# A change to a kernel

A Trainium2 kernel in Tile for eight cores. Each change is traced through the code before it is run; then its result is given, and at the end why.

## The reference

~~~python
import numpy as np
import jax
import jax.numpy as jnp
def _softmax(x, axis=-1):
    return jax.nn.softmax(x, axis=axis)
def _gelu(x):
    return jax.nn.gelu(x, approximate=True)
def _silu(x):
    return jax.nn.silu(x)
def _sigmoid(x):
    return jax.nn.sigmoid(x)
def _layernorm(x, axis=-1, eps=1e-05):
    m = jnp.mean(x, axis=axis, keepdims=True)
    v = jnp.var(x, axis=axis, keepdims=True)
    return (x - m) / jnp.sqrt(v + eps)
def _scatter_add(tgt, idx, src, axis=0):
    return tgt.at[idx].add(src)
def _segment_sum(src, seg, n):
    return jax.ops.segment_sum(src, seg, n)
kernel_name = 'mk_perceiver_d1_seqx_r2_ac9f15'
def setup_float32(seed: int=0):
    np.random.seed(seed)
    _w = jnp.asarray
    def _rec_inputs():
        import jax
        import jax.numpy as jnp
        _rk = jax.random.key(0)
        x = -7.109e-05 + 0.9999 * jax.random.normal(jax.random.fold_in(_rk, 1), (1, 256, 2048), jnp.float32)
        _lenS = 256 - jax.random.randint(jax.random.fold_in(_rk, 7), (1,), 0, max(1, 256 // 4) + 1, jnp.int32)
        _lenS2 = 25088 - jax.random.randint(jax.random.fold_in(_rk, 8), (1,), 0, max(1, 25088 // 4) + 1, jnp.int32)
        _ctx_4096P = jax.random.normal(jax.random.fold_in(_rk, 11), (1, 16, 2048), jnp.float32)
        _ctx_4096c = jax.random.dirichlet(jax.random.fold_in(_rk, 511), 0.3 * jnp.ones((16,), jnp.float32), (1, 25088))
        _ctx_4096t = jnp.einsum('bsk,bkd->bsd', _ctx_4096c, _ctx_4096P)
        _ctx_4096t = _ctx_4096t * jax.lax.rsqrt(jnp.mean(jnp.square(_ctx_4096t)) + 1e-12) * 0.953939
        ctx_4096 = -0.00010331 + 0.999899 * (_ctx_4096t + 0.3 * jax.random.normal(jax.random.fold_in(_rk, 611), (1, 25088, 2048), jnp.float32))
        return (x, ctx_4096)
    x, ctx_4096 = _rec_inputs()
    def _L0_xattn_setup():
        import jax, jax.numpy as jnp
        import numpy as np
        key = jax.random.key(0)
        k1, k2 = jax.random.split(key)
        B, Lq, Lk, D = (16, 512, 1024, 2048)
        query = jax.random.normal(k1, (B, Lq, D), dtype=jnp.float32)
        key_t = jax.random.normal(k2, (B, Lk, D), dtype=jnp.float32)
        return {'query': query, 'key': key_t}
    _L0_xattn_all = _L0_xattn_setup()
    _L0_xattn_in = {k: v for k, v in _L0_xattn_all.items() if k in ()}
    del _L0_xattn_all
    def _L0_attn_setup():
        import jax, jax.numpy as jnp
        import numpy as np
        EMB = 2048
        HEADS = 32
        SCALE = 4
        D = EMB // HEADS
        HKV = HEADS // SCALE
        B, S = (2, 1024)
        key = jax.random.key(0)
        ks = jax.random.split(key, 7)
        std = 0.02
        return {'x': jax.random.normal(ks[0], (B, S, EMB), jnp.float32), 'Wq': jax.random.normal(ks[1], (EMB, D, HEADS), jnp.float32) * std, 'bq': jnp.zeros((D, HEADS), jnp.float32), 'Wk': jax.random.normal(ks[2], (EMB, D, HKV), jnp.float32) * std, 'bk': jnp.zeros((D, HKV), jnp.float32), 'Wv': jax.random.normal(ks[3], (EMB, D, HKV), jnp.float32) * std, 'bv': jnp.zeros((D, HKV), jnp.float32)}
    _L0_attn_all = _L0_attn_setup()
    _L0_attn_in = {k: v for k, v in _L0_attn_all.items() if k in ('Wq', 'bq', 'Wk', 'bk', 'Wv', 'bv')}
    del _L0_attn_all
    def _L0_ffn_setup():
        import jax, jax.numpy as jnp
        import numpy as np
        BATCH, TOK, DIM, OUT = (4, 1024, 2048, 2048)
        E, R, TOP_K = (8, 16, 2)
        SCALING = 16.0 / R
        key = jax.random.key(0)
        ks = jax.random.split(key, 6)
        return {'x': jax.random.normal(ks[0], (BATCH, TOK, DIM), dtype=jnp.float32), 'W_base': jax.random.normal(ks[1], (OUT, DIM), dtype=jnp.float32) / np.sqrt(DIM), 'b_base': jax.random.normal(ks[2], (OUT,), dtype=jnp.float32) * 0.01, 'W_gate': jax.random.normal(ks[3], (E, DIM), dtype=jnp.float32) * 0.01, 'A': jax.random.normal(ks[4], (E, R, DIM), dtype=jnp.float32) / np.sqrt(DIM), 'B': jax.random.normal(ks[5], (OUT, OUT // OUT * R * 0 + R), dtype=jnp.float32)[None].repeat(E, 0) * 0.0 + jax.random.normal(ks[5], (E, OUT, R), dtype=jnp.float32) * 0.02}
    _L0_ffn_all = _L0_ffn_setup()
    _L0_ffn_in = {k: v for k, v in _L0_ffn_all.items() if k in ('W_base', 'b_base', 'W_gate', 'A', 'B')}
    del _L0_ffn_all
    return {'x': x, 'ctx_4096': ctx_4096, 'L0_attn_Wq': _L0_attn_in['Wq'], 'L0_attn_bq': _L0_attn_in['bq'], 'L0_attn_Wk': _L0_attn_in['Wk'], 'L0_attn_bk': _L0_attn_in['bk'], 'L0_attn_Wv': _L0_attn_in['Wv'], 'L0_attn_bv': _L0_attn_in['bv'], 'L0_ffn_W_base': _L0_ffn_in['W_base'], 'L0_ffn_b_base': _L0_ffn_in['b_base'], 'L0_ffn_W_gate': _L0_ffn_in['W_gate'], 'L0_ffn_A': _L0_ffn_in['A'], 'L0_ffn_B': _L0_ffn_in['B']}
def reference_float32(x, ctx_4096, L0_attn_Wq, L0_attn_bq, L0_attn_Wk, L0_attn_bk, L0_attn_Wv, L0_attn_bv, L0_ffn_W_base, L0_ffn_b_base, L0_ffn_W_gate, L0_ffn_A, L0_ffn_B):
    import jax
    import jax.numpy as jnp
    def _L0_xattn_ref(query, key):
        import jax, jax.numpy as jnp
        import numpy as np
        a = jnp.einsum('bqd,bkd->bqk', query, key)
        e = jax.nn.softmax(a, axis=-1)
        c = jnp.einsum('bqk,bkd->bqd', e, key)
        return c
    def _L0_attn_ref(x, Wq, bq, Wk, bk, Wv, bv):
        import jax, jax.numpy as jnp
        import numpy as np
        EMB = 2048
        HEADS = 32
        SCALE = 4
        D = EMB // HEADS
        HKV = HEADS // SCALE
        B, S = (2, 1024)
        q = jnp.einsum('bse,edh->bsdh', x, Wq) + bq
        k = jnp.einsum('bse,edh->bsdh', x, Wk) + bk
        v = jnp.einsum('bse,edh->bsdh', x, Wv) + bv
        k = jnp.repeat(k, SCALE, axis=-1)
        v = jnp.repeat(v, SCALE, axis=-1)
        scores = jnp.einsum('bsdh,bseh->bsde', q, k) / np.float32(np.sqrt(D))
        attn = jax.nn.softmax(scores, axis=-1)
        out = jnp.einsum('bsde,bseh->bsdh', attn, v)
        return out.reshape(x.shape[:-1] + (EMB,))
    def _L0_ffn_ref(x, W_base, b_base, W_gate, A, B):
        import jax, jax.numpy as jnp
        import numpy as np
        BATCH, TOK, DIM, OUT = (4, 1024, 2048, 2048)
        E, R, TOP_K = (8, 16, 2)
        SCALING = 16.0 / R
        result = jnp.einsum('bnd,od->bno', x, W_base) + b_base
        logits = jnp.einsum('bnd,ed->bne', x, W_gate)
        probs = jax.nn.softmax(logits.astype(jnp.float32), axis=-1)
        top_p, top_i = jax.lax.top_k(probs, TOP_K)
        top_p = top_p / jnp.sum(top_p, axis=-1, keepdims=True)
        top_p = top_p.astype(x.dtype)
        route_w = jnp.sum(jax.nn.one_hot(top_i, E, dtype=x.dtype) * top_p[..., None], axis=-2)
        h = jnp.einsum('bnd,erd->bner', x, A)
        hw = h * route_w[..., None]
        delta = jnp.einsum('bner,eor->bno', hw, B)
        return result + delta * SCALING
    x = x + _L0_xattn_ref(_layernorm(x, axis=-1), ctx_4096)
    x = x + _L0_attn_ref(_layernorm(x, axis=-1), L0_attn_Wq, L0_attn_bq, L0_attn_Wk, L0_attn_bk, L0_attn_Wv, L0_attn_bv)
    x = x + _L0_ffn_ref(_layernorm(x, axis=-1), L0_ffn_W_base, L0_ffn_b_base, L0_ffn_W_gate, L0_ffn_A, L0_ffn_B)
    return x
_drawn_inputs = setup_float32
def setup_float32(seed=0):
    import zlib
    import numpy as np
    out = dict(_drawn_inputs(seed))
    spreads = {'L0_attn_bq': (0.0, 0.8), 'L0_attn_bk': (0.0, 0.8), 'L0_attn_bv': (0.0, 0.8)}
    factors = {'L0_ffn_b_base': 8.0}
    for name, (base, spread) in spreads.items():
        noise = np.random.default_rng([zlib.crc32(name.encode()), seed]).standard_normal(out[name].shape)
        drawn = base * np.exp(spread * noise) if base else spread * noise
        out[name] = jnp.asarray(drawn.astype(out[name].dtype))
    for name, factor in factors.items():
        out[name] = (out[name] * factor).astype(out[name].dtype)
    return out
def setup_inputs():
    return {k: jnp.asarray(v).astype(jnp.bfloat16) for k, v in setup_float32(0).items()}
def reference(**inputs):
    out = reference_float32(**{k: v.astype(jnp.float32) for k, v in inputs.items()})
    return jax.tree.map(lambda v: v.astype(jnp.bfloat16), out)
~~~

## The kernel

This version passes the check below. Parts that the changes do not touch are left out, as marked.

~~~python
import concourse.bass as bass
import concourse.tile as tile
from concourse import mybir
bf = mybir.dt.bfloat16
f32 = mybir.dt.float32
u32 = mybir.dt.uint32
AF = mybir.ActivationFunctionType
ALU = mybir.AluOpType
AX = mybir.AxisListType
G8 = [list(range(8))]
ALL = ("core_a", "core_b", "hbm")
def input_shard_spec():
    return {
        "ctx_4096": (None, ALL, None),
        "L0_attn_Wq": (ALL, None, None),
        "L0_ffn_W_base": (ALL, None),
        "L0_ffn_b_base": (ALL,),
        "L0_ffn_B": (None, ALL, None),
    }
CT = 4096
T0 = 25 * CT
T1 = T0 + 9 * CT
QT = T1 + 8 * CT
P0O = QT + 32768
CONST = P0O + 4352
WC = 392
def kernel(tc, ins, outs):
# ... lines 28 to 35 left out
    wqs_loc = nc.dram_tensor("wqs_loc", [128, 1024], bf)
    wqs_all = nc.dram_tensor("wqs_all", [1024, 1024], bf)
    with tc.sbuf_pool(name="big", bufs=1) as sp, tc.psum_pool(name="ps", bufs=1) as pp, tc.manual_schedule(engines={mybir.EngineType.Activation, mybir.EngineType.Pool, mybir.EngineType.SP, mybir.EngineType.DVE, mybir.EngineType.PE}):
        cnt = [0]
        def st(shape, dt, off):
            cnt[0] += 1
            return sp.tile(shape, dt, name=f"s{cnt[0]}", offset=off)
        def pt(shape, dt, bank):
            cnt[0] += 1
            return pp.tile(shape, dt, name=f"p{cnt[0]}", offset=bank * 2048)
        coff = [CONST]
        def const(shape, dt):
            n = 1
            for s in shape[1:]:
                n *= s
            nb = n * mybir.dt.size(dt)
            o = coff[0]
            coff[0] += (nb + 31) // 32 * 32
            return st(shape, dt, o)
        ident = const([128, 128], bf)
# ... lines 56 to 76 left out
        def load_ctx(t):
            ct[t] = st([128, 2048], bf, t * CT)
            if t < 24:
                nc.sync.dma_start(out=ct[t][:], in_=ctx[0, t * 128:(t + 1) * 128, :])
            else:
                nc.sync.dma_start(out=ct[t][0:64, :], in_=ctx[0, 3072:3136, :])
        xo = st([32, 2048], bf, 17 * CT)
        sel = const([128, 16], bf)
# ... lines 85 to 90 left out
        nc.sync.dma_start(out=xo[:], in_=x[0, bass.ds(pid * 32, 32), :])
        nc.sync.dma_start(out=sel[:], in_=ident[:, bass.ds(pid * 16, 16)])
        for t in range(8, 17):
            load_ctx(t)
        def own_x_T(bank):
            ps = pt([128, 16, 32], bf, bank)
            for t in range(16):
                nc.tensor.transpose(ps[:, t, :], xo[:].rearrange("p (m t) -> p t m", t=16)[:, t], ident[0:32, 0:32])
            nc.scalar.copy(xmT[:], ps[:])
        def rsqrt(y, v, hv, a):
            i32 = mybir.dt.int32
            n = y.shape[1]
            nc.vector.tensor_scalar(out=y.bitcast(i32), in0=v.bitcast(i32), scalar1=-0.5, scalar2=float(0x5F3759DF), op0=ALU.mult, op1=ALU.add)
            nc.vector.tensor_scalar(out=hv, in0=v, scalar1=-0.5, scalar2=None, op0=ALU.mult)
            for _ in range(3):
                for c in range(n):
                    k = slice(c, c + 1)
                    nc.vector.scalar_tensor_tensor(out=a[:, k], in0=y[:, k], scalar=hv[:, k], in1=y[:, k], op0=ALU.mult, op1=ALU.mult)
                nc.vector.scalar_tensor_tensor(out=y, in0=a, scalar=1.5, in1=y, op0=ALU.add, op1=ALU.mult)
        qT = st([128, 2, 64, 128], bf, QT)
        def x_center(h):
            scr = st([128, 2048], bf, (22 + h) * CT)
            a, b = (1024, 2048)
            s = xst[:, h]
            nc.vector.reduce_sum(out=s[:, 0:1], in_=xt[h][:, 0:a], axis=AX.X)
            nc.scalar.activation(out=scr[:, a:b], in_=xt[h][:, a:b], func=AF.Copy, accum_out=s[:, 1:2])
            nc.vector.tensor_tensor(out=s[:, 2:3], in0=s[:, 0:1], in1=s[:, 1:2], op=ALU.add)
            nc.vector.tensor_scalar(out=s[:, 2:3], in0=s[:, 2:3], scalar1=1.0 / 2048, scalar2=None, op0=ALU.mult)
            nc.vector.tensor_scalar(out=xt[h][:], in0=xt[h][:], scalar1=s[:, 2:3], scalar2=None, op0=ALU.subtract)
            xT = st([128, 1024], f32, (20 + h) * CT)
            nc.vector.transpose(xT[:], xt[h][:].bitcast(f32))
            return xT, scr
        def x_var(h, scr):
            s = xst[:, h]
            nc.scalar.activation(out=scr[:], in_=xt[h][:], func=AF.Square, accum_out=s[:, 3:4])
        def x_rstd(h):
            s = xst[:, h]
            nc.vector.tensor_scalar(out=s[:, 4:5], in0=s[:, 3:4], scalar1=1.0 / 2048, scalar2=1e-5, op0=ALU.mult, op1=ALU.add)
            rsqrt(s[:, 6:7], s[:, 4:5], s[:, 0:1], s[:, 1:2])
            nc.vector.tensor_scalar(out=s[:, 7:8], in0=s[:, 6:7], scalar1=-1.0, scalar2=None, op0=ALU.mult)
        def q_round(h, c, xT, bank, n_dve):
            ps = pt([128, 4, 512], f32, bank)
            xb = xT[:].bitcast(bf)
# ... lines 134 to 145 left out
        T = [None] * 3
        P = [None] * 3
        poff = [P0O, T0 + 8 * CT, T1]
        def do_T(b, k):
            if T[b] is None:
                T[b] = st([128, len(blocks[b]), 2048], bf, toff[b])
            t = blocks[b][k]
            n = 64 if t == 24 else 128
            nc.vector.transpose(T[b][0:n, k, :].bitcast(f32), ct[t][0:n, :].bitcast(f32))
# ... lines 155 to 191 left out
        def tail_sum(h):
            nc.vector.tensor_tensor(out=la[:, h, 0:1], in0=la[:, h, 0:1], in1=sm[:, h, 15:16], op=ALU.add)
# ... lines 194 to 212 left out
        def prep_wq():
            wq = st([128, 2, 2048], bf, T1 + CT)
            qt = [st([128, 512], f32, T1 + 3 * CT + i * 2048) for i in range(2)]
            ws = st([128, 1024], bf, T1 + 7 * CT + 2048)
            for c in range(2):
                nc.sync.dma_start(out=wq[:, c], in_=Wq.rearrange("(p a) d h -> a p (d h)", a=2)[c])
            for c in range(2):
                v = wq[:, c].rearrange("p (x r) -> p x r", r=4)
                for k in range(2):
                    nc.gpsimd.tensor_tensor(out=qt[k][:], in0=v[:, :, 2 * k], in1=v[:, :, 2 * k + 1], op=ALU.add)
                nc.gpsimd.tensor_tensor(out=ws[:, c * 512:(c + 1) * 512], in0=qt[0][:], in1=qt[1][:], op=ALU.add)
            return ws
# ... lines 225 to 270 left out
        PT = st([128, 25, 256], bf, T1 + CT)
        dgs = st([128, 2, 2, 128], bf, T1 + CT + 12800)
        def alphas(h):
            nc.scalar.activation(out=al[:, h, 0:2], in_=mr[:, h, 0:2], func=AF.Exp, bias=sm[:, h, 3:4], scale=xst[:, h, 6:7])
            for b in range(2):
                nc.vector.tensor_scalar(out=dgs[:, h, b], in0=ident[:], scalar1=al[:, h, b:b + 1], scalar2=None, op0=ALU.mult)
            nc.vector.tensor_tensor(out=sm[:, h, 8:10], in0=la[:, h, 0:2], in1=al[:, h, 0:2], op=ALU.mult)
            nc.vector.tensor_tensor(out=sm[:, h, 8:9], in0=sm[:, h, 8:9], in1=sm[:, h, 9:10], op=ALU.add)
            nc.vector.tensor_tensor(out=mlx[:, h, 1:2], in0=sm[:, h, 8:9], in1=la[:, h, 2:3], op=ALU.add)
            nc.vector.tensor_scalar(out=mlx[:, h, 0:1], in0=sm[:, h, 3:4], scalar1=-1.0, scalar2=None, op0=ALU.mult)
# ... lines 281 to 296 left out
        with tc.collective(replica_groups=G8, shared_outs=[wqs_all[:]], sems=1) as cc:
            inc = cc.remote_dma_broadcast_einops(wqs_all[:].rearrange("a b -> (a b)"), wqs_loc[:].rearrange("a b -> (a b)"),
                                                 remote_sem=cc.sems[0], repeat="R c -> S (R c)")
            cc.wait_inc(cc.sems[0], inc, acquire=[wqs_all[:]])
        qk(2, 1, 24, 43)
        for k in range(7):
# ... lines 303 to 307 left out
        with tc.collective(replica_groups=G8, shared_outs=[mla[:]], sems=1) as cc:
            inc = cc.remote_dma_broadcast_einops(mla[:], mlx[:].rearrange("p h k -> p (h k)"), remote_sem=cc.sems[0],
                                                 repeat="R p f -> S p R f")
            cc.wait_inc(cc.sems[0], inc, acquire=[mla[:]])
        ct_t = [ct[blocks[b][k]] for (b, k) in order]
        acc = {}
        def pv(t, lo, hi, n0=0, n1=25):
            if t not in acc:
                acc[t] = pt([128, 256], f32, t % 4)
            for n in range(n0, n1):
                m = 64 if n == 24 else 128
                nc.tensor.matmul(acc[t][:, lo:hi], lhsT=ct_t[n][0:m].rearrange("k (m t) -> k t m", t=16)[:, t],
                                 rhs=PT[0:m, n, lo:hi], start=(n == 0), stop=(n == 24))
# ... lines 321 to 328 left out
        mo = [P0O + 512]
        def misc(shape, dt):
            n = mybir.dt.size(dt)
            for v in shape[1:]:
                n *= v
            o = mo[0]
            mo[0] += (n + 31) // 32 * 32
            assert mo[0] <= CONST
            return st(shape, dt, o)
# ... lines 338 to 342 left out
        maskf = misc([128, 32], f32)
# ... lines 344 to 346 left out
        ones1 = misc([1, 128], bf)
# ... lines 348 to 356 left out
        nc.vector.reciprocal(out=gs[:, :, 19], in_=gs[:, :, 18])
# ... lines 358 to 365 left out
        W = st([128, 3, 16, 512], bf, T1 + CT + 12800)
        bo = [T0]
        def phb(shape, dt, at=None):
            n = mybir.dt.size(dt)
            for v in shape[1:]:
                n *= v
            o = bo[0] if at is None else at
            if at is None:
                bo[0] += (n + 31) // 32 * 32
                assert bo[0] <= T1 + CT
            return st(shape, dt, o)
        recvs = [phb([128, 3, 8, 32], bf) for _ in range(5)] + [phb([128, 1, 8, 32], bf)]
        xs = phb([128, 2, 32], f32)
        def recv(t):
            return recvs[t // 3][:, t % 3]
        x1all = phb([128, 16, 8, 32], bf)
        G = phb([128, 256], f32)
        x12 = phb([128, 16, 2, 32], f32)
        x1b = phb([128, 16, 32], bf)
        SG = bo[0]
# ... lines 386 to 407 left out
        def wsums(t):
            if t not in (4, 7, 10, 13):
                return
            c = (t - 4) // 3
            src = wbn[:, c] if c < 3 else gn[:]
            o = fs[c] = phb([128 if c < 3 else 8, 5, 128], bf, T0 + 1536 * c)
            with nc.allow_low_precision(reason="sums of 4 and 16 bf16 weights, accumulated in fp32"):
                nc.vector.tensor_reduce(out=o[:, 0:4], in_=src.rearrange("p (m g r) -> p g m r", g=4, r=4), axis=AX.X, op=ALU.add)
                nc.vector.tensor_reduce(out=o[:, 4], in_=o[:, 0:4].rearrange("p g m -> p m g"), axis=AX.X, op=ALU.add)
        stp = pt([128, 2, 32], f32, 5)
        def evac(t):
            nc.vector.tensor_tensor(out=send[t % 3][:].rearrange("p s t -> p (s t)"), in0=acc[t][:], in1=G[:], op=ALU.mult)
        def combine(t):
            a = x12[:, t, 0]
            nc.vector.tensor_reduce(out=a, in_=recv(t).rearrange("p r t -> p t r"), axis=AX.X, op=ALU.add)
            nc.vector.tensor_tensor(out=a, in0=a, in1=xmT[:, t], op=ALU.add)
            if t == 15:
                nc.vector.tensor_tensor(out=x12[:, t, 1], in0=a, in1=a, op=ALU.mult)
            nc.scalar.copy(x1b[:, t], a)
            if t < 15:
                nc.scalar.activation(out=x12[:, t, 1], in_=a, func=AF.Square)
        def accum(t):
            if t == 1:
                nc.vector.tensor_tensor(out=xs[:], in0=x12[:, 0], in1=x12[:, 1], op=ALU.add)
            elif t > 1:
                nc.vector.tensor_tensor(out=xs[:], in0=xs[:], in1=x12[:, t], op=ALU.add)
        def stats(src, first):
            nc.tensor.matmul(stp[:].rearrange("p a t -> p (a t)"), lhsT=ones[:], rhs=src.rearrange("p a t -> p (a t)"),
                             start=first, stop=not first)
        pj = pt([128, 3, 2, 64], f32, 6)
        cs = pt([128, 3, 2, 64], f32, 7)
        def proj(dst, src, t):
            for cg in range(4):
                nc.tensor.matmul(dst[32 * cg:32 * cg + 32], lhsT=src,
                                 rhs=W[:, :, t].rearrange("p s (d g) -> p s g d", g=8)[:, :, 2 * cg:2 * cg + 2],
                                 start=(t == 0), stop=(t == 15), tile_position=(0, 32 * cg))
        def bc_x1(cc, t, sem):
            return cc.remote_dma_broadcast_einops(x1all[:, t], x1b[:, t], remote_sem=sem, repeat="R p t -> S p R t")
        with tc.collective(replica_groups=G8, shared_outs=[r[:] for r in recvs] + [x1all[:]], sems=18) as cc:
            agi = 0
            for t in range(16):
# ... lines 449 to 451 left out
                inc = cc.remote_dma_broadcast_einops(recv(t), send[t % 3][:], remote_sem=cc.sems[t],
                                                     rearrange="R p S f -> S p R f")
                cc.wait_inc(cc.sems[t], inc, acquire=[recv(t)])
                if t >= 1:
                    combine(t - 1)
# ... lines 457 to 462 left out
            combine(15)
            cc.wait_inc(cc.sems[16], agi, acquire=[x1all[:, 0:15]])
            inc = bc_x1(cc, 15, cc.sems[17])
            cc.wait_inc(cc.sems[17], inc, acquire=[x1all[:, 15:16]])
        for t in range(13):
            proj(cs, onesb[:], t)
# ... lines 469 to 474 left out
        fo = [0]
        def tmp(shape, dt):
            n = mybir.dt.size(dt)
            for v in shape[1:]:
                n *= v
            o = fo[0]
            fo[0] += (n + 31) // 32 * 32
            assert fo[0] <= T0
            return st(shape, dt, o)
        bbr = tmp([1, 256], bf)
        nc.sync.dma_start(out=bbr[:], in_=bb.rearrange("(o f) -> o f", o=1))
        wt = tmp([128, 16, WC], bf)
        wsum = tmp([128, 6, WC], bf)
        bt = tmp([128, 256], bf)
        def ffn_T(k):
            ps = pt([128, 2, WC], bf, (4, 5, 7)[k % 3])
            n = 2 if k < 10 else 1
            for i in range(n):
                t = 2 * k + i
                for c in range(3):
                    src = wbn[:, c].rearrange("p (m t) -> p t m", t=16)[:, t] if k < 8 else fs[c][:, t - 16]
                    nc.tensor.transpose(ps[:, i, c * 128:(c + 1) * 128], src, ident[:])
                src = gn[:].rearrange("p (m t) -> p t m", t=16)[:, t] if k < 8 else fs[3][:, t - 16]
                nc.tensor.transpose(ps[:, i, 384:392], src, ident[0:8, 0:8])
            o = wt[:, 2 * k:2 * k + n] if k < 8 else wsum[:, 2 * k - 16:2 * k - 16 + n]
            nc.scalar.copy(o, ps[:, 0:n])
        st1 = tmp([128, 2, 32], f32)
        s1 = tmp([128, 8], f32)
# ... lines 503 to 513 left out
        QK = tmp([128, 2, 2, 64], bf)
        Vd = tmp([128, 2, 2, 64], bf)
        def fix(a, b):
            nc.vector.scalar_tensor_tensor(out=yf[:, a:b], in0=csb[:, a:b], scalar=s1[:, 2:3], in1=pj[:, a:b], op0=ALU.mult, op1=ALU.add)
            nc.vector.scalar_tensor_tensor(out=QK[:] if a == 0 else Vd[:, :, 0], in0=yf[:, a:b] if a == 0 else yf[:, 2],
                                           scalar=s1[:, 5:6], in1=biasB[:, a:b] if a == 0 else biasB[:, 2],
                                           op0=ALU.mult, op1=ALU.add)
        Qm = tmp([128, 2, 32, 64], bf)
        def qmask(t0, t1, eng):
            if eng is nc.scalar:
                for t in range(t0, t1):
                    eng.activation(out=Qm[:, :, t], in_=QK[:, 0], func=AF.Copy, scale=maskf[:, t:t + 1])
            else:
                n = t1 - t0
                eng.tensor_tensor(out=Qm[:, :, t0:t1], in0=QK[:, 0].unsqueeze(2).to_broadcast([128, 2, n, 64]),
                                  in1=mask[:, t0:t1].unsqueeze(1).unsqueeze(3).to_broadcast([128, 2, n, 64]), op=ALU.mult)
        fix(0, 2)
        qmask(0, 8, nc.vector)
        qmask(8, 15, nc.scalar)
        qmask(15, 23, nc.gpsimd)
        qmask(23, 32, nc.vector)
        fix(2, 3)
        nc.vector.tensor_scalar(out=st2[:], in0=stp[:], scalar1=16.0, scalar2=None, op0=ALU.mult)
        for k in range(6):
            ffn_T(k)
        VT1 = tmp([128, 9, 32], bf)
        nc.gpsimd.memset(VT1[:, 8], 1.0)
        nc.scalar.copy(Vd[:, :, 1], Vd[:, :, 0])
        S = [pt([128, 8, 64], f32, 2), pt([128, 8, 64], f32, 3)]
        smx = tmp([128, 16], f32)
        Sx = tmp([128, 16, 64], f32)
        Pa = tmp([128, 16, 64], bf)
        PTm = tmp([128, 8, 256], bf)
        def scores(c):
            for pr in range(8):
                for g in range(2):
                    p = 8 * c + pr
                    nc.tensor.matmul(S[c][:, pr], lhsT=Qm[:, g, 2 * p:2 * p + 2].rearrange("p t d -> p (t d)"), rhs=QK[:, 1, g],
                                     start=(g == 0), stop=(g == 1))
        def smax(c):
            r = slice(8 * c, 8 * c + 8)
            nc.vector.tensor_reduce(out=smx[:, r], in_=S[c][:], axis=AX.X, op=ALU.max)
            nc.vector.tensor_tensor(out=Sx[:, r], in0=S[c][:], in1=smx[:, r].unsqueeze(2).to_broadcast([128, 8, 64]), op=ALU.subtract)
            nc.scalar.activation(out=Pa[:, r], in_=Sx[:, r], func=AF.Exp, scale=0.125)
        def p_trans(k):
            ps = pt([128, 2, 256], f32, k)
            for i in range(2):
                q = 2 * k + i
                nc.tensor.matmul(ps[:, i].rearrange("p (m u) -> p m u", u=2), lhsT=Pa[:, 2 * q:2 * q + 2].rearrange("p a e -> p (a e)"),
                                 rhs=ident[:].unsqueeze(2).to_broadcast([128, 128, 2]), start=True, stop=True)
            if k % 2:
                nc.vector.tensor_copy(PTm[:, 2 * k:2 * k + 2], ps[:])
            else:
                nc.scalar.copy(PTm[:, 2 * k:2 * k + 2], ps[:])
        fa = pt([128, 2, 256], f32, 4)
        fh = pt([128, 2, 136], f32, 7)
        def ffn_a(lhs, rhs, first):
            for h in range(2):
                nc.tensor.matmul(fa[:, h], lhsT=lhs[:, 4 * h:4 * h + 4].rearrange("p r t -> p (r t)"), rhs=rhs[:, 0:256],
                                 start=first and h == 0, stop=False)
        def ffn_h(lhs, rhs, first, last):
            for h in range(2):
                nc.tensor.matmul(fh[:, h], lhsT=lhs[:, 4 * h:4 * h + 4].rearrange("p r t -> p (r t)"), rhs=rhs[:, 256:392],
                                 start=first and h == 0, stop=last and h == 1)
        def ffn_x(t0, t1):
            for t in range(t0, t1):
                ffn_a(x1all[:, t], wt[:, t], t == 0)
                ffn_h(x1all[:, t], wt[:, t], t == 0, False)
        scores(0)
        scores(1)
        vps = pt([128, 2, 128], bf, 6)
        for g in range(2):
            nc.tensor.transpose(vps[:, g], Vd[:, g].rearrange("p u e -> p (u e)"), ident[:])
        smax(0)
        for k in (6, 7):
            ffn_T(k)
        smax(1)
        for k in (8, 9, 10):
            ffn_T(k)
        p_trans(0)
        p_trans(1)
        nc.vector.tensor_copy(VT1[:, 0:8].rearrange("p (c g) t -> p g c t", g=2), vps[:].rearrange("p g (c t) -> p g c t", t=32))
        bps = pt([128, 256], bf, 6)
        for c in range(2):
            nc.tensor.transpose(bps[:, c * 128:(c + 1) * 128], bn[:, c].rearrange("p e r -> p (e r)"), ident[:])
        ffn_x(0, 2)
        p_trans(2)
        p_trans(3)
        nc.scalar.copy(bt[:], bps[:])
        ffn_x(2, 4)
        O = [pt([128, 16, 9], f32, 0), pt([128, 16, 9], f32, 1)]
        for q in range(8):
            for t2 in range(2):
                for hf in range(2):
                    nc.tensor.matmul(O[hf][:, 2 * q + t2], lhsT=PTm[64 * hf:64 * hf + 64, q, t2 * 128:t2 * 128 + 128],
                                     rhs=VT1[64 * hf:64 * hf + 64, :, 4 * q + 2 * hf + t2], start=True, stop=True)
        rec = tmp([128, 2, 16], f32)
        Oa = tmp([128, 2, 16, 4], f32)
        us = tmp([128, 4, 2, 32], f32)
        Ob = tmp([128, 4, 32], f32)
        pay = tmp([128, 4, 32], bf)
        pst = tmp([128, 2, 32], f32)
        Oall = tmp([128, 4, 8, 32], bf)
        sall = tmp([128, 2, 8, 32], f32)
        nm = tmp([128, 8, 32], bf)
        xr = tmp([128, 4, 32], f32)
        nc.gpsimd.tensor_tensor(out=xr[:], in0=x12[:, 0:16:4, 0], in1=x12[:, 1:16:4, 0], op=ALU.add)
        for k in (2, 3):
            nc.gpsimd.tensor_tensor(out=xr[:], in0=xr[:], in1=x12[:, k:16:4, 0], op=ALU.add)
        nc.gpsimd.tensor_scalar(out=xr[:], in0=xr[:], scalar1=2.0, scalar2=None, op0=ALU.mult)
        for hf in range(2):
            nc.vector.reciprocal(out=rec[:, hf], in_=O[hf][:, :, 8])
        for hf in range(2):
            nc.vector.tensor_scalar(out=Oa[:, hf], in0=O[hf][:, :, 0:4], scalar1=hm[:, 0:1], scalar2=None, op0=ALU.mult)
        for hf in range(2):
            nc.vector.scalar_tensor_tensor(out=Oa[:, hf], in0=O[hf][:, :, 4:8], scalar=hm[:, 1:2], in1=Oa[:, hf], op0=ALU.mult, op1=ALU.add)
        for hf in range(2):
            nc.vector.tensor_tensor(out=Ob[:].rearrange("p g (q f u) -> p f g q u", q=8, f=2)[:, hf],
                                    in0=Oa[:, hf].rearrange("p (q u) g -> p g q u", u=2),
                                    in1=rec[:, hf].rearrange("p (q u) -> p q u", u=2).unsqueeze(1).to_broadcast([128, 4, 8, 2]), op=ALU.mult)
        nc.vector.tensor_copy(pay[:], Ob[:])
        nc.vector.scalar_tensor_tensor(out=us[:, :, 1], in0=Ob[:], scalar=4.0, in1=xr[:], op0=ALU.mult, op1=ALU.add)
        nc.scalar.mul(us[:, :, 0], Ob[:], 4.0)
        nc.vector.tensor_tensor(out=us[:, :, 1], in0=us[:, :, 1], in1=Ob[:], op=ALU.mult)
        sp2 = pt([128, 2, 32], f32, 5)
        nc.tensor.matmul(sp2[:].rearrange("p a t -> p (a t)"), lhsT=ones[:], rhs=st2[:].rearrange("p a t -> p (a t)"), start=True, stop=False)
        ffn_x(4, 9)
        for k in range(4):
            nc.tensor.matmul(sp2[:].rearrange("p a t -> p (a t)"), lhsT=ones[:], rhs=us[:, k].rearrange("p a t -> p (a t)"),
                             start=False, stop=(k == 3))
        m2 = tmp([128, 32], f32)
        nc.vector.tensor_scalar(out=pst[:, 0], in0=sp2[:, 0], scalar1=-1.0, scalar2=None, op0=ALU.mult)
        nc.vector.tensor_tensor(out=m2[:], in0=pst[:, 0], in1=pst[:, 0], op=ALU.mult)
        nc.vector.scalar_tensor_tensor(out=pst[:, 1], in0=sp2[:, 1], scalar=1e-5, in1=m2[:], op0=ALU.add, op1=ALU.subtract)
        with tc.collective(replica_groups=G8, shared_outs=[Oall[:], sall[:]], sems=2) as cc:
            inc = cc.remote_dma_broadcast_einops(Oall[:], pay[:], remote_sem=cc.sems[0], repeat="R p g t -> S p g R t")
            cc.wait_inc(cc.sems[0], inc, acquire=[Oall[:]])
            inc = cc.remote_dma_broadcast_einops(sall[:], pst[:], remote_sem=cc.sems[1], repeat="R p g t -> S p g R t")
            cc.wait_inc(cc.sems[1], inc, acquire=[sall[:]])
        ffn_x(9, 16)
        rp = pt([128, 2, 256], f32, 6)
        for h in range(2):
            nc.tensor.matmul(rp[:, h], lhsT=ones1[:], rhs=bbr[:], start=(h == 0), stop=False)
            for t in range(16):
                nc.tensor.matmul(rp[:, h].rearrange("p (m t) -> p t m", t=16)[:, t],
                                 lhsT=x1all[:, t, 4 * h:4 * h + 4].rearrange("p r t -> p (r t)"), rhs=sel[:], start=False, stop=False)
        for g in range(4):
            ffn_h(Oall[:, g], wsum[:, g], False, False)
        for g in range(4):
            ffn_a(Oall[:, g], wsum[:, g], False)
        nc.vector.tensor_copy(nm[:], sall[:, 0])
        rsp = pt([128, 2], f32, 2)
        for h in range(2):
            nc.tensor.matmul(rsp[:, h:h + 1], lhsT=sall[0:1, 1, 4 * h:4 * h + 4].rearrange("p r t -> p (r t)"), rhs=maskf[0:1, 0:1],
                             start=True, stop=True)
        ffn_h(nm[:], wsum[:, 4], False, True)
        ffn_a(nm[:], wsum[:, 4], False)
        for h in range(2):
            for g in range(4):
                nc.tensor.matmul(rp[:, h].rearrange("p (m g r) -> p g m r", g=4, r=4)[:, g],
                                 lhsT=Oall[:, g, 4 * h:4 * h + 4].rearrange("p r t -> p (r t)"),
                                 rhs=sel[:].unsqueeze(2).to_broadcast([128, 16, 4]), start=False, stop=(g == 3 and h == 1))
        rsw = tmp([128, 4, 2], f32)
        rs2 = rsw[:, 3]
        rsd = tmp([128, 2, 256], f32)
        io = tmp([128, 8], f32)
        for e in range(8):
            nc.gpsimd.memset(io[:, e:e + 1], float(e))
        nc.vector.tensor_copy(rsw[:, 0], rsp[:])
        rsqrt(rs2, rsw[:, 0], rsw[:, 1], rsw[:, 2])
        ga = tmp([128, 2, 16], f32)
        gi = tmp([128, 2, 8], u32)
        gx = tmp([128, 2, 2], f32)
        gr = tmp([128, 2, 2, 8], f32)
        gd = tmp([128, 8, 2], f32)
        nc.vector.tensor_copy(ga[:, :, 0:8], fh[:, :, 128:136])
        for h in range(2):
            nc.vector.max(out=ga[:, h, 8:16], in_=ga[:, h, 0:8])
        nc.vector.tensor_tensor(out=gd[:, 0], in0=ga[:, :, 9], in1=ga[:, :, 8], op=ALU.subtract)
        for h in range(2):
            nc.scalar.activation(out=gd[:, 2, h:h + 1], in_=gd[:, 0, h:h + 1], func=AF.Exp, scale=rs2[:, h:h + 1])
        for h in range(2):
            nc.vector.max_index(out=gi[:, h], in_max=ga[:, h, 8:16], in_values=ga[:, h, 0:8])
        nc.vector.tensor_copy(gx[:], gi[:, :, 0:2])
        nc.scalar.copy(rsd[:], rp[:])
        for h in range(2):
            nc.vector.tensor_scalar(out=gr[:, h, 0], in0=io[:], scalar1=gx[:, h, 0:1], scalar2=None, op0=ALU.is_equal)
            nc.vector.tensor_scalar(out=gr[:, h, 1], in0=io[:], scalar1=gx[:, h, 1:2], scalar2=gd[:, 2, h:h + 1], op0=ALU.is_equal, op1=ALU.mult)
        nc.vector.tensor_scalar(out=gd[:, 3], in0=gd[:, 2], scalar1=1.0, scalar2=None, op0=ALU.add)
        nc.vector.tensor_tensor(out=gr[:, :, 0], in0=gr[:, :, 0], in1=gr[:, :, 1], op=ALU.add)
        nc.vector.reciprocal(out=gd[:, 4], in_=gd[:, 3])
        hw = tmp([128, 2, 8, 16], bf)
        hwT = tmp([128, 2, 128], bf)
        hwp = pt([128, 2, 128], bf, 3)
        fin = [tmp([128, 256], bf) for _ in range(2)]
        og = [tmp([128, 8, 256], bf) for _ in range(2)]
        for h in range(2):
            nc.vector.scalar_tensor_tensor(out=hw[:, h], in0=fh[:, h, 0:128].rearrange("p (e r) -> p e r", r=16), scalar=gd[:, 4, h:h + 1],
                                           in1=gr[:, h, 0].unsqueeze(2).to_broadcast([128, 8, 16]), op0=ALU.mult, op1=ALU.mult)
        for h in range(2):
            nc.tensor.transpose(hwp[:, h], hw[:, h].rearrange("p e r -> p (e r)"), ident[:])
        nc.scalar.copy(hwT[:, 0], hwp[:, 0])
        nc.vector.tensor_copy(hwT[:, 1], hwp[:, 1])
        for h in range(2):
            nc.tensor.matmul(fa[:, h], lhsT=hwT[:, h], rhs=bt[:], start=False, stop=(h == 1))
        with tc.collective(replica_groups=G8, shared_outs=[og[0][:], og[1][:]], sems=2) as cc:
            for h in range(2):
                nc.vector.scalar_tensor_tensor(out=fin[h][:], in0=fa[:, h], scalar=rs2[:, h:h + 1], in1=rsd[:, h], op0=ALU.mult, op1=ALU.add)
                inc = cc.remote_dma_broadcast_einops(og[h][:], fin[h][:], remote_sem=cc.sems[h], repeat="R p f -> S p R f")
                cc.wait_inc(cc.sems[h], inc, acquire=[og[h][:]])
        for h in range(2):
            nc.sync.dma_start(out=out[0, 128 * h:128 * h + 128, :], in_=og[h][:].rearrange("p r f -> p (r f)"))
~~~

## The check

Each version is built for the chip and then run in the instruction-level simulator with its race detector on. The run must end, and the outputs must be finite and agree with the reference within bounds. A version can fail by a data race, a semaphore race, a deadlock, NaN or inf, wrong values, a read of memory that it has not written, or a refusal by the build. The simulator fills memory that was never written with NaN and refuses most reads of bytes that still belong to an earlier tile. Tile gives a tile its slot at its first write; tiles of one tag take their slots in the order in which the code first writes them, while other ready work may be reordered; a deadlock over slots is found when the kernel is built.

## Change 1, to the kernel above

~~~diff
--- before.py
+++ after.py
@@ -97,16 +97,18 @@
             for t in range(16):
                 nc.tensor.transpose(ps[:, t, :], xo[:].rearrange("p (m t) -> p t m", t=16)[:, t], ident[0:32, 0:32])
             nc.scalar.copy(xmT[:], ps[:])
-        def rsqrt(y, v, hv, a):
+        def rsqrt(y, v, a, u):
             i32 = mybir.dt.int32
-            n = y.shape[1]
+            cols = [slice(c, c + 1) for c in range(y.shape[1])]
             nc.vector.tensor_scalar(out=y.bitcast(i32), in0=v.bitcast(i32), scalar1=-0.5, scalar2=float(0x5F3759DF), op0=ALU.mult, op1=ALU.add)
-            nc.vector.tensor_scalar(out=hv, in0=v, scalar1=-0.5, scalar2=None, op0=ALU.mult)
-            for _ in range(3):
-                for c in range(n):
-                    k = slice(c, c + 1)
-                    nc.vector.scalar_tensor_tensor(out=a[:, k], in0=y[:, k], scalar=hv[:, k], in1=y[:, k], op0=ALU.mult, op1=ALU.mult)
-                nc.vector.scalar_tensor_tensor(out=y, in0=a, scalar=1.5, in1=y, op0=ALU.add, op1=ALU.mult)
+            for k in cols:
+                nc.vector.scalar_tensor_tensor(out=a[:, k], in0=y[:, k], scalar=v[:, k], in1=y[:, k], op0=ALU.mult, op1=ALU.mult)
+            nc.vector.scalar_tensor_tensor(out=y, in0=a, scalar=-3.0, in1=y, op0=ALU.add, op1=ALU.mult)
+            for k in cols:
+                nc.vector.scalar_tensor_tensor(out=a[:, k], in0=y[:, k], scalar=v[:, k], in1=y[:, k], op0=ALU.mult, op1=ALU.mult)
+            nc.vector.tensor_scalar(out=y, in0=y, scalar1=-0.01171875, scalar2=None, op0=ALU.mult)
+            nc.vector.scalar_tensor_tensor(out=u, in0=a, scalar=-40.0 / 3, in1=a, op0=ALU.add, op1=ALU.mult)
+            nc.vector.scalar_tensor_tensor(out=y, in0=u, scalar=80.0, in1=y, op0=ALU.add, op1=ALU.mult)
         qT = st([128, 2, 64, 128], bf, QT)
         def x_center(h):
             scr = st([128, 2048], bf, (22 + h) * CT)
@@ -486,8 +488,8 @@
         wt = tmp([128, 16, WC], bf)
         wsum = tmp([128, 6, WC], bf)
         bt = tmp([128, 256], bf)
-        def ffn_T(k):
-            ps = pt([128, 2, WC], bf, (4, 5, 7)[k % 3])
+        def ffn_T(k, bank):
+            ps = pt([128, 2, WC], bf, bank)
             n = 2 if k < 10 else 1
             for i in range(n):
                 t = 2 * k + i
@@ -529,16 +531,13 @@
                                   in1=mask[:, t0:t1].unsqueeze(1).unsqueeze(3).to_broadcast([128, 2, n, 64]), op=ALU.mult)
         fix(0, 2)
         qmask(0, 8, nc.vector)
-        qmask(8, 15, nc.scalar)
-        qmask(15, 23, nc.gpsimd)
-        qmask(23, 32, nc.vector)
+        qmask(21, 32, nc.gpsimd)
+        qmask(8, 21, nc.vector)
         fix(2, 3)
+        nc.gpsimd.tensor_copy(Vd[:, :, 1], Vd[:, :, 0])
         nc.vector.tensor_scalar(out=st2[:], in0=stp[:], scalar1=16.0, scalar2=None, op0=ALU.mult)
-        for k in range(6):
-            ffn_T(k)
         VT1 = tmp([128, 9, 32], bf)
         nc.gpsimd.memset(VT1[:, 8], 1.0)
-        nc.scalar.copy(Vd[:, :, 1], Vd[:, :, 0])
         S = [pt([128, 8, 64], f32, 2), pt([128, 8, 64], f32, 3)]
         smx = tmp([128, 16], f32)
         Sx = tmp([128, 16, 64], f32)
@@ -561,58 +560,59 @@
                 q = 2 * k + i
                 nc.tensor.matmul(ps[:, i].rearrange("p (m u) -> p m u", u=2), lhsT=Pa[:, 2 * q:2 * q + 2].rearrange("p a e -> p (a e)"),
                                  rhs=ident[:].unsqueeze(2).to_broadcast([128, 128, 2]), start=True, stop=True)
-            if k % 2:
+            if k < 3:
                 nc.vector.tensor_copy(PTm[:, 2 * k:2 * k + 2], ps[:])
             else:
                 nc.scalar.copy(PTm[:, 2 * k:2 * k + 2], ps[:])
         fa = pt([128, 2, 256], f32, 4)
-        fh = pt([128, 2, 136], f32, 7)
-        def ffn_a(lhs, rhs, first):
+        hp = pt([32, 136], f32, 7)
+        def ffn_a(lhs, rhs, first, last=False):
             for h in range(2):
                 nc.tensor.matmul(fa[:, h], lhsT=lhs[:, 4 * h:4 * h + 4].rearrange("p r t -> p (r t)"), rhs=rhs[:, 0:256],
-                                 start=first and h == 0, stop=False)
+                                 start=first and h == 0, stop=last and h == 1)
         def ffn_h(lhs, rhs, first, last):
-            for h in range(2):
-                nc.tensor.matmul(fh[:, h], lhsT=lhs[:, 4 * h:4 * h + 4].rearrange("p r t -> p (r t)"), rhs=rhs[:, 256:392],
-                                 start=first and h == 0, stop=last and h == 1)
+            nc.tensor.matmul(hp[:], lhsT=lhs, rhs=rhs[:, 256:392], start=first, stop=last)
         def ffn_x(t0, t1):
             for t in range(t0, t1):
                 ffn_a(x1all[:, t], wt[:, t], t == 0)
-                ffn_h(x1all[:, t], wt[:, t], t == 0, False)
+                ffn_h(x1b[:, t], wt[:, t], t == 0, False)
+        for k in range(5):
+            ffn_T(k, (4, 5, 7)[k % 3])
         scores(0)
         scores(1)
         vps = pt([128, 2, 128], bf, 6)
         for g in range(2):
             nc.tensor.transpose(vps[:, g], Vd[:, g].rearrange("p u e -> p (u e)"), ident[:])
         smax(0)
-        for k in (6, 7):
-            ffn_T(k)
+        for k in (5, 6):
+            ffn_T(k, (4, 5, 7)[k % 3])
         smax(1)
-        for k in (8, 9, 10):
-            ffn_T(k)
         p_trans(0)
         p_trans(1)
         nc.vector.tensor_copy(VT1[:, 0:8].rearrange("p (c g) t -> p g c t", g=2), vps[:].rearrange("p g (c t) -> p g c t", t=32))
+        ffn_T(7, 5)
         bps = pt([128, 256], bf, 6)
         for c in range(2):
             nc.tensor.transpose(bps[:, c * 128:(c + 1) * 128], bn[:, c].rearrange("p e r -> p (e r)"), ident[:])
-        ffn_x(0, 2)
         p_trans(2)
         p_trans(3)
         nc.scalar.copy(bt[:], bps[:])
-        ffn_x(2, 4)
+        ffn_x(0, 4)
         O = [pt([128, 16, 9], f32, 0), pt([128, 16, 9], f32, 1)]
         for q in range(8):
             for t2 in range(2):
                 for hf in range(2):
                     nc.tensor.matmul(O[hf][:, 2 * q + t2], lhsT=PTm[64 * hf:64 * hf + 64, q, t2 * 128:t2 * 128 + 128],
                                      rhs=VT1[64 * hf:64 * hf + 64, :, 4 * q + 2 * hf + t2], start=True, stop=True)
+        for k in (8, 9, 10):
+            ffn_T(k, 2 + k % 2)
         rec = tmp([128, 2, 16], f32)
         Oa = tmp([128, 2, 16, 4], f32)
         us = tmp([128, 4, 2, 32], f32)
         Ob = tmp([128, 4, 32], f32)
         pay = tmp([128, 4, 32], bf)
         pst = tmp([128, 2, 32], f32)
+        nmo = tmp([128, 32], bf)
         Oall = tmp([128, 4, 8, 32], bf)
         sall = tmp([128, 2, 8, 32], f32)
         nm = tmp([128, 8, 32], bf)
@@ -621,6 +621,9 @@
         for k in (2, 3):
             nc.gpsimd.tensor_tensor(out=xr[:], in0=xr[:], in1=x12[:, k:16:4, 0], op=ALU.add)
         nc.gpsimd.tensor_scalar(out=xr[:], in0=xr[:], scalar1=2.0, scalar2=None, op0=ALU.mult)
+        io = tmp([32, 8], f32)
+        for e in range(8):
+            nc.gpsimd.memset(io[:, e:e + 1], float(e))
         for hf in range(2):
             nc.vector.reciprocal(out=rec[:, hf], in_=O[hf][:, :, 8])
         for hf in range(2):
@@ -637,88 +640,88 @@
         nc.vector.tensor_tensor(out=us[:, :, 1], in0=us[:, :, 1], in1=Ob[:], op=ALU.mult)
         sp2 = pt([128, 2, 32], f32, 5)
         nc.tensor.matmul(sp2[:].rearrange("p a t -> p (a t)"), lhsT=ones[:], rhs=st2[:].rearrange("p a t -> p (a t)"), start=True, stop=False)
-        ffn_x(4, 9)
+        ffn_x(4, 12)
         for k in range(4):
             nc.tensor.matmul(sp2[:].rearrange("p a t -> p (a t)"), lhsT=ones[:], rhs=us[:, k].rearrange("p a t -> p (a t)"),
                              start=False, stop=(k == 3))
+        ffn_x(12, 16)
+        for g in range(4):
+            ffn_h(pay[:, g], wsum[:, g], False, False)
         m2 = tmp([128, 32], f32)
+        sc = tmp([32, 32], f32)
+        s3 = tmp([32, 8], f32)
         nc.vector.tensor_scalar(out=pst[:, 0], in0=sp2[:, 0], scalar1=-1.0, scalar2=None, op0=ALU.mult)
+        nc.vector.tensor_copy(nmo[:], pst[:, 0])
         nc.vector.tensor_tensor(out=m2[:], in0=pst[:, 0], in1=pst[:, 0], op=ALU.mult)
         nc.vector.scalar_tensor_tensor(out=pst[:, 1], in0=sp2[:, 1], scalar=1e-5, in1=m2[:], op0=ALU.add, op1=ALU.subtract)
-        with tc.collective(replica_groups=G8, shared_outs=[Oall[:], sall[:]], sems=2) as cc:
+        ffn_h(nmo[:], wsum[:, 4], False, True)
+        nc.vector.scalar_tensor_tensor(out=sc[:], in0=pst[0:32, 1], scalar=1.0, in1=maskf[0:32], op0=ALU.mult, op1=ALU.mult, accum_out=s3[:, 0:1])
+        rsqrt(s3[:, 1:2], s3[:, 0:1], s3[:, 2:3], s3[:, 3:4])
+        hwa = tmp([128, 8, 32], bf)
+        hwT = tmp([128, 32], bf)
+        ga = tmp([32, 16], f32)
+        gi = tmp([32, 8], u32)
+        gx = tmp([32, 2], f32)
+        gr = tmp([32, 2, 8], f32)
+        gd = tmp([32, 8], f32)
+        hw = tmp([32, 8, 16], bf)
+        with tc.collective(replica_groups=G8, shared_outs=[Oall[:], sall[:], hwa[:]], sems=3) as cc:
             inc = cc.remote_dma_broadcast_einops(Oall[:], pay[:], remote_sem=cc.sems[0], repeat="R p g t -> S p g R t")
             cc.wait_inc(cc.sems[0], inc, acquire=[Oall[:]])
             inc = cc.remote_dma_broadcast_einops(sall[:], pst[:], remote_sem=cc.sems[1], repeat="R p g t -> S p g R t")
             cc.wait_inc(cc.sems[1], inc, acquire=[sall[:]])
-        ffn_x(9, 16)
-        rp = pt([128, 2, 256], f32, 6)
-        for h in range(2):
-            nc.tensor.matmul(rp[:, h], lhsT=ones1[:], rhs=bbr[:], start=(h == 0), stop=False)
-            for t in range(16):
-                nc.tensor.matmul(rp[:, h].rearrange("p (m t) -> p t m", t=16)[:, t],
-                                 lhsT=x1all[:, t, 4 * h:4 * h + 4].rearrange("p r t -> p (r t)"), rhs=sel[:], start=False, stop=False)
-        for g in range(4):
-            ffn_h(Oall[:, g], wsum[:, g], False, False)
-        for g in range(4):
-            ffn_a(Oall[:, g], wsum[:, g], False)
+            nc.vector.tensor_copy(ga[:, 0:8], hp[:, 128:136])
+            nc.vector.max(out=ga[:, 8:16], in_=ga[:, 0:8])
+            nc.vector.tensor_tensor(out=gd[:, 0:1], in0=ga[:, 9:10], in1=ga[:, 8:9], op=ALU.subtract)
+            nc.scalar.activation(out=gd[:, 1:2], in_=gd[:, 0:1], func=AF.Exp, scale=s3[:, 1:2])
+            nc.vector.max_index(out=gi[:], in_max=ga[:, 8:16], in_values=ga[:, 0:8])
+            nc.vector.tensor_copy(gx[:], gi[:, 0:2])
+            nc.vector.tensor_scalar(out=gr[:, 0], in0=io[:], scalar1=gx[:, 0:1], scalar2=None, op0=ALU.is_equal)
+            nc.vector.tensor_scalar(out=gr[:, 1], in0=io[:], scalar1=gx[:, 1:2], scalar2=gd[:, 1:2], op0=ALU.is_equal, op1=ALU.mult)
+            nc.vector.tensor_scalar(out=gd[:, 2:3], in0=gd[:, 1:2], scalar1=1.0, scalar2=None, op0=ALU.add)
+            nc.vector.tensor_tensor(out=gr[:, 0], in0=gr[:, 0], in1=gr[:, 1], op=ALU.add)
+            nc.vector.reciprocal(out=gd[:, 3:4], in_=gd[:, 2:3])
+            nc.vector.tensor_scalar(out=gr[:, 0], in0=gr[:, 0], scalar1=s3[:, 1:2], scalar2=None, op0=ALU.mult)
+            nc.vector.scalar_tensor_tensor(out=hw[:], in0=hp[:, 0:128].rearrange("p (e r) -> p e r", r=16), scalar=gd[:, 3:4],
+                                           in1=gr[:, 0].unsqueeze(2).to_broadcast([32, 8, 16]), op0=ALU.mult, op1=ALU.mult)
+            rp = pt([128, 2, 256], f32, 6)
+            for h in range(2):
+                nc.tensor.matmul(rp[:, h], lhsT=ones1[:], rhs=bbr[:], start=(h == 0), stop=False)
+                for t in range(16):
+                    nc.tensor.matmul(rp[:, h].rearrange("p (m t) -> p t m", t=16)[:, t],
+                                     lhsT=x1all[:, t, 4 * h:4 * h + 4].rearrange("p r t -> p (r t)"), rhs=sel[:], start=False, stop=False)
+            for g in range(4):
+                ffn_a(Oall[:, g], wsum[:, g], False)
+            for h in range(2):
+                for g in range(4):
+                    nc.tensor.matmul(rp[:, h].rearrange("p (m g r) -> p g m r", g=4, r=4)[:, g],
+                                     lhsT=Oall[:, g, 4 * h:4 * h + 4].rearrange("p r t -> p (r t)"),
+                                     rhs=sel[:].unsqueeze(2).to_broadcast([128, 16, 4]), start=False, stop=False)
+            hwp = pt([128, 32], bf, 3)
+            nc.tensor.transpose(hwp[:], hw[:].rearrange("p e r -> p (e r)"), ident[0:32, 0:32])
+            nc.vector.tensor_copy(hwT[:], hwp[:])
+            inc = cc.remote_dma_broadcast_einops(hwa[:], hwT[:], remote_sem=cc.sems[2], repeat="R p t -> S p R t")
+            cc.wait_inc(cc.sems[2], inc, acquire=[hwa[:]])
         nc.vector.tensor_copy(nm[:], sall[:, 0])
         rsp = pt([128, 2], f32, 2)
         for h in range(2):
             nc.tensor.matmul(rsp[:, h:h + 1], lhsT=sall[0:1, 1, 4 * h:4 * h + 4].rearrange("p r t -> p (r t)"), rhs=maskf[0:1, 0:1],
                              start=True, stop=True)
-        ffn_h(nm[:], wsum[:, 4], False, True)
-        ffn_a(nm[:], wsum[:, 4], False)
-        for h in range(2):
-            for g in range(4):
-                nc.tensor.matmul(rp[:, h].rearrange("p (m g r) -> p g m r", g=4, r=4)[:, g],
-                                 lhsT=Oall[:, g, 4 * h:4 * h + 4].rearrange("p r t -> p (r t)"),
-                                 rhs=sel[:].unsqueeze(2).to_broadcast([128, 16, 4]), start=False, stop=(g == 3 and h == 1))
+        ffn_a(nm[:], wsum[:, 4], False, True)
         rsw = tmp([128, 4, 2], f32)
         rs2 = rsw[:, 3]
-        rsd = tmp([128, 2, 256], f32)
-        io = tmp([128, 8], f32)
-        for e in range(8):
-            nc.gpsimd.memset(io[:, e:e + 1], float(e))
+        fs_ = tmp([128, 2, 256], f32)
         nc.vector.tensor_copy(rsw[:, 0], rsp[:])
         rsqrt(rs2, rsw[:, 0], rsw[:, 1], rsw[:, 2])
-        ga = tmp([128, 2, 16], f32)
-        gi = tmp([128, 2, 8], u32)
-        gx = tmp([128, 2, 2], f32)
-        gr = tmp([128, 2, 2, 8], f32)
-        gd = tmp([128, 8, 2], f32)
-        nc.vector.tensor_copy(ga[:, :, 0:8], fh[:, :, 128:136])
         for h in range(2):
-            nc.vector.max(out=ga[:, h, 8:16], in_=ga[:, h, 0:8])
-        nc.vector.tensor_tensor(out=gd[:, 0], in0=ga[:, :, 9], in1=ga[:, :, 8], op=ALU.subtract)
+            nc.scalar.activation(out=fs_[:, h], in_=fa[:, h], func=AF.Copy, scale=rs2[:, h:h + 1])
         for h in range(2):
-            nc.scalar.activation(out=gd[:, 2, h:h + 1], in_=gd[:, 0, h:h + 1], func=AF.Exp, scale=rs2[:, h:h + 1])
-        for h in range(2):
-            nc.vector.max_index(out=gi[:, h], in_max=ga[:, h, 8:16], in_values=ga[:, h, 0:8])
-        nc.vector.tensor_copy(gx[:], gi[:, :, 0:2])
-        nc.scalar.copy(rsd[:], rp[:])
-        for h in range(2):
-            nc.vector.tensor_scalar(out=gr[:, h, 0], in0=io[:], scalar1=gx[:, h, 0:1], scalar2=None, op0=ALU.is_equal)
-            nc.vector.tensor_scalar(out=gr[:, h, 1], in0=io[:], scalar1=gx[:, h, 1:2], scalar2=gd[:, 2, h:h + 1], op0=ALU.is_equal, op1=ALU.mult)
-        nc.vector.tensor_scalar(out=gd[:, 3], in0=gd[:, 2], scalar1=1.0, scalar2=None, op0=ALU.add)
-        nc.vector.tensor_tensor(out=gr[:, :, 0], in0=gr[:, :, 0], in1=gr[:, :, 1], op=ALU.add)
-        nc.vector.reciprocal(out=gd[:, 4], in_=gd[:, 3])
-        hw = tmp([128, 2, 8, 16], bf)
-        hwT = tmp([128, 2, 128], bf)
-        hwp = pt([128, 2, 128], bf, 3)
+            nc.tensor.matmul(rp[:, h], lhsT=hwa[:, 4 * h:4 * h + 4].rearrange("p r t -> p (r t)"), rhs=bt[:], start=False, stop=(h == 1))
         fin = [tmp([128, 256], bf) for _ in range(2)]
         og = [tmp([128, 8, 256], bf) for _ in range(2)]
-        for h in range(2):
-            nc.vector.scalar_tensor_tensor(out=hw[:, h], in0=fh[:, h, 0:128].rearrange("p (e r) -> p e r", r=16), scalar=gd[:, 4, h:h + 1],
-                                           in1=gr[:, h, 0].unsqueeze(2).to_broadcast([128, 8, 16]), op0=ALU.mult, op1=ALU.mult)
-        for h in range(2):
-            nc.tensor.transpose(hwp[:, h], hw[:, h].rearrange("p e r -> p (e r)"), ident[:])
-        nc.scalar.copy(hwT[:, 0], hwp[:, 0])
-        nc.vector.tensor_copy(hwT[:, 1], hwp[:, 1])
-        for h in range(2):
-            nc.tensor.matmul(fa[:, h], lhsT=hwT[:, h], rhs=bt[:], start=False, stop=(h == 1))
         with tc.collective(replica_groups=G8, shared_outs=[og[0][:], og[1][:]], sems=2) as cc:
             for h in range(2):
-                nc.vector.scalar_tensor_tensor(out=fin[h][:], in0=fa[:, h], scalar=rs2[:, h:h + 1], in1=rsd[:, h], op0=ALU.mult, op1=ALU.add)
+                nc.vector.tensor_tensor(out=fin[h][:], in0=rp[:, h], in1=fs_[:, h], op=ALU.add)
                 inc = cc.remote_dma_broadcast_einops(og[h][:], fin[h][:], remote_sem=cc.sems[h], repeat="R p f -> S p R f")
                 cc.wait_inc(cc.sems[h], inc, acquire=[og[h][:]])
         for h in range(2):
~~~

### Trace

1. Hunks in order.
- `rsqrt(y, v, a, u)`: a new polynomial; its scratch arguments change meaning.
- `ffn_T(k, bank)`: the bank becomes an argument.
- `qmask` ranges: DVE 0–8 and 8–21, Pool 21–32. The copy of `Vd[:, :, 1]` moves from ScalarE to Pool.
- `p_trans`: evacuation is on DVE for k<3 and ScalarE for k=3.
- `fh` [128,2,136] becomes `hp` [32,136], bank 7, fed by `x1b`, `pay`, `nmo`.
- `ffn_T` calls move: banks 4,5,7,4,5, then 7,4, then 5, then 2,3,2.
- New `nmo`, `sc`, `s3`, `hwa`, `fs_`; `io` moves up. The router runs on 32 own tokens. The collective gains `hwa` and a third semaphore.
- `rp` takes the LoRA term; `fin = rp + fs_`.

2. `rsqrt` algebra. Does it still converge to v^-1/2? Let a1 = v·y1², with y1 the Newton iterate. After `(a - 3)*y`, y = -2·y1. The second `a` is then 4·a1. y times -0.01171875 is 0.0234375·y1. u = 16a1² - 53.33a1, and plus 80 the factor is 0.375a1² - 1.25a1 + 1.875, which is (3a1² - 10a1 + 15)/8, the third-order step. At a1 = 1 it gives 1.0. A 3.4% seed falls to about 2e-3 and then to about 1e-8. The algebra is right.

3. Callers of `rsqrt`. `x_rstd` passes `s[:, 0:1], s[:, 1:2]`, both scratch by then, and reads only column 6 afterwards. `rsqrt(rs2, rsw[:, 0], rsw[:, 1], rsw[:, 2])` has n=2 and distinct rows. The new `s3` call uses columns 1,0,2,3. v is now read until the second `a` loop; in the three printed calls it aliases no scratch. A call in the left-out lines cannot be judged.

4. Masks. 0–8, 8–21 and 21–32 cover all 32 tokens once. Pool reads `QK` and `mask` in SBUF, never PSUM. The `Vd` copy follows `fix(2, 3)` in the code and is SBUF to SBUF, so it is legal on Pool.

5. Bank walk for `ffn_T`. k=0..4 use 4,5,7,4,5. Bank 5 held `stp`, whose last read, `st2`, is issued earlier. k=5 takes 7 and k=6 takes 4; `fa` and `hp` are created earlier by `pt(...)`, but their first write is `ffn_x(0, 4)`, after both copies are issued. `ffn_T(7, 5)` precedes `sp2`'s first write. k=8,9,10 use 2,3,2: `p_trans(2)` and `p_trans(3)` held those banks and their copies are issued earlier. `rsp` and `hwp` come later. No older tile is accessed after its successor's first write.

6. Can the moved work form a cycle of queues? ScalarE runs T0–T4 copies, exp of c=0, T5 and T6, exp of c=1, T7, the k=3 copy, `bt`, then T8–T10. PE issues in matching order, and T10 needs only T8's copy to free bank 2. DVE runs both `smax` parts, the `p_trans(0)` and `p_trans(1)` copies, `VT1`, then `p_trans(2)`. Every wait points backwards in the code, so no cycle forms.

7. Are the weights complete before use? `ffn_x(0, 4)` reads `wt` 0–3 and `ffn_x(12, 16)` reads up to 15; k=0..7 writes 0–15. `ffn_h(pay...)` reads `wsum` 0–3 and `nmo` uses 4; k=8,9,10 write indices 0–4. All are issued earlier.

8. `hp` operands. `x1b[:, t]` is [128,32] and `rhs[:, 256:392]` is 136 wide, so the output is [32,136]. `combine` writes `x1b` for all 16 t, the last through `combine(15)`. Is `x1b` overwritten before this late read? It sits at T0+17664 to T0+18688 (8192+256+8192+1024 before `x12`, which is not yet counted), while `fs` tiles sit at T0+1536c.

9. Correction to step 8: adding `x12`'s 4096 puts `x1b` at T0+21760 to T0+22784. The four `fs` tiles end at T0+5888, so they miss it, and `tmp` asserts `fo[0] <= T0`. Left-out placements start from `SG`, past `x1b`, unless given another `at`; that cannot be judged.

10. Accumulation bits. `hp` starts at t=0 only and stops at `nmo`; no other group opens in bank 7 meanwhile. The Trainium skill's PSUM page says a starting matmul clears the whole bank over its quadrants, so `fa` and `rp`, which start only at h=0, have their h=1 half overwrite on its first write. `rp` gets its LoRA addition with `start=False` in the same open group, with no other tile in bank 6.

11. Does `sc` select each token's own variance? `proj` puts tokens on partitions 32·cg+t, and `qmask` selects token t with column t, so `maskf[0:32]` must be the identity; `accum_out` then yields `pst[p,1,p]`. Row p=0 reads column 0, p=17 column 17, p=31 column 31. This takes the accumulator as a sum. The skill page on advanced details describes a per-partition accumulator for fused reductions but does not state the operator for this instruction, so some risk remains.

12. Router shapes. `max` reads 8 values, `max_index` writes [32,8] u32, and `io` [32,8] is filled by Pool memsets before. All starts are partition 0, so two SBUF inputs share a quadrant. Each instruction has one PSUM input: `hw` takes `hp` alone and `fin` takes `rp` alone.

13. Scaling. Earlier, the LoRA term joined `fa` and was scaled by `rs2`. Now `gr` is multiplied by `s3[:, 1:2]` before `hw`, and the product enters unscaled `rp`. `fs_` is `fa*rs2`. The sum is the same: residual, bias, rstd·base, rstd·route·LoRA. `hw` rows are e·16+r, matching `bn`'s "p e r" in `bt`.

14. Third broadcast. `hwT` is [128,32] and `hwa` [128,8,32], using the pattern of `bc_x1`. `hwa` is listed in `shared_outs` and read only after `acquire=[hwa[:]]`. Semaphore 2 serves this alone. Its dependency runs PE to DVE to the send; PE's earlier `ffn_a(Oall...)` waits only on semaphore 0, already sent by every core. Core r fills slot r, and `hwa[:, 4*h:4*h+4]` gives the 128 tokens of half h. No core needs another's third send in order to issue its own.

15. Final reads. Both `rp` LoRA matmuls precede `fin`. DVE reading `rp[:, 0]` shares bank 6 with h=1's matmul, and the tile dependency on that bank orders them. `fs_` reads bank 4 after the last `ffn_a(nm...)`. Removed `rsd`, `fh` and `gd[:, 4]` have no remaining printed reader. New scratch replaces similar old scratch, so growth is small.

16. Weighing: no certain or likely fault appears. The riskiest new access is the late cross-core use of `hwa`, closed by `cc.wait_inc(cc.sems[2], inc, acquire=[hwa[:]])`; the remaining doubts are the accumulator form in `sc` and a left-out `rsqrt` caller. The forecast is that the version passes.

Verdict before the run: it passes the check (chance of passing: 83 in 100).

### Result

The version passed the check.

## Why change 1 passed

A near version gave wrong values:

~~~text
AssertionError: relative error 1.140803e-01 > 2e-2
assert 0.11408025437388636 < 0.02
~~~

From that version to this one:

~~~diff
--- before.py
+++ after.py
@@ -535,4 +535,5 @@
         qmask(8, 21, nc.vector)
         fix(2, 3)
+        nc.gpsimd.tensor_copy(Vd[:, :, 1], Vd[:, :, 0])
         nc.vector.tensor_scalar(out=st2[:], in0=stp[:], scalar1=16.0, scalar2=None, op0=ALU.mult)
         VT1 = tmp([128, 9, 32], bf)
~~~

The place that could most easily have broken is the second half of `Vd`. `fix(2, 3)` writes only `Vd[:, :, 0]`. The transposes into `vps` take `Vd[:, g]` as "p (u e)", so u=1 becomes rows 64 to 127, and `VT1[64 * hf:64 * hf + 64, ...]` with hf=1 reads those rows for `O[1]`. The change deletes `nc.scalar.copy(Vd[:, :, 1], Vd[:, :, 0])`; the added `nc.gpsimd.tensor_copy(Vd[:, :, 1], Vd[:, :, 0])` keeps the half filled. It comes after `fix(2, 3)`, before the transposes, and touches SBUF only.

The near version differs by that one line, and its run ended with "relative error 1.140803e-01 > 2e-2". Nothing printed wrote `Vd[:, :, 1]` there, so every hf=1 attention numerator used foreign values; the denominators came from the memset `VT1[:, 8]` and stayed right. The values were finite, not NaN, likely because `tmp` places `Vd` below `T0`, where ctx tiles had stood; the message does not say this. The deciding rule comes from the code: every half read by the transpose needs its own writer. The behaviour on a chip was not run.

The trace in hindsight. The forecast was right. Step 4 decided it only in part: it placed the Pool copy after `fix(2, 3)` and checked its legality, but never followed u=1 to rows 64 to 127 of `VT1` and `O[1]`.

Step 8 is false: "It sits at T0+17664 to T0+18688". With the 4096 bytes of `x12` the range is T0+21760 to T0+22784, as step 9 says; `fs` ends at T0+5888.

Step 11 rested on left-out lines for `maskf` and on an assumed summing accumulator. The pass settles that doubt for these inputs in the simulator. Steps 3 and 9 left a hidden `rsqrt` caller and hidden `phb` placements open; the pass shows no fault there. No second fault was named.

Step 15's "growth is small" is also off: by the printed shapes the replaced scratch shrinks, from 3520 to 3360 bytes per partition.

To carry over. When a change moves a duplicating copy to another engine, check that it still exists between the write of the first half and the transpose that reads both halves, and follow the copied half to the matmul rows it feeds.
